# A change to a kernel

A Trainium2 kernel in raw Bass. Each change is traced through the code before it is run; then its result is given, and at the end why.

## The inputs

From the reference program:

~~~python
kernel_name = 'mk_macaron_d2_jaxref_r8_4e11c7'
~~~

The reference program's inputs, by name, type and shape:

~~~text
L0_attn_hidden_states: float32 [1, 1024, 512]
L0_attn_w_qkv: float32 [768, 512]
L0_attn_b_qkv: float32 [768]
L0_attn_w_dense: float32 [512, 512]
L0_attn_b_dense: float32 [512]
L0_ffn_gate_w: float32 [16, 512]
L0_ffn_bias: float32 [16]
L0_ffn_Wg: float32 [16, 256, 512]
L0_ffn_Wu: float32 [16, 256, 512]
L0_ffn_Wd: float32 [16, 512, 256]
L0_ffn_Sg: float32 [256, 512]
L0_ffn_Su: float32 [256, 512]
L0_ffn_Sd: float32 [512, 256]
L1_attn_Wqkv: float32 [512, 384]
L1_attn_bqkv: float32 [384]
L1_attn_Wo: float32 [128, 512]
L1_attn_bo: float32 [512]
L1_ffn_up: float32 [16, 32, 128]
L1_ffn_down: float32 [16, 128, 32]
L1_ffn_perm: int32 [512]
~~~

## The kernel

This version passes the check below. Parts that the changes do not touch are left out, as marked.

~~~python
from contextlib import ExitStack
import concourse.bass as bass
from concourse import mybir
ALU = mybir.AluOpType
ACT = mybir.ActivationFunctionType
AX = mybir.AxisListType
F32 = mybir.dt.float32
F32R = mybir.dt.float32r
BF16 = mybir.dt.bfloat16
I32 = mybir.dt.int32
U32 = mybir.dt.uint32
P = 128
S = 1024
H = 512
T = S // P
KT = H // P
CH = 512
NCH = S // CH
EPS = 1e-5
E = 16
# ... lines 21 to 34 left out
ROUTE_COLS = 2 * T - 1 + TOPK + E
# ... lines 36 to 53 left out
    def load_x(self, sp, rows, more=None):
# ... lines 55 to 112 left out
    def __init__(self, sem, name="norm"):
# ... lines 114 to 122 left out
def transpose_tile(m, pe, nm, bank, t, ready=True):
# ... lines 124 to 145 left out
def some(count):
    return not isinstance(count, int) or count > 0
def moe_layer(m, name):
# ... lines 149 to 151 left out
    with ExitStack() as ctx:
        def sb(what, shape, dt=F32):
            return ctx.enter_context(nc.sbuf_tensor(f"{name}_{what}", shape, dt))
        def sem(what):
            return m.semaphore(f"{name}_{what}")
# ... lines 157 to 174 left out
        with ExitStack() as part:
            def sb(what, shape, dt=F32):
                return part.enter_context(nc.sbuf_tensor(f"{name}_{what}", shape, dt))
            def pb(what, shape, dt=F32):
                return part.enter_context(nc.psum_tensor(f"{name}_{what}", shape, dt))
# ... lines 180 to 188 left out
            consts = sb("consts", [P, ROUTE_COLS])
# ... lines 190 to 196 left out
            mask = sb("mask", [P, T, E], BF16)
# ... lines 198 to 201 left out
            before = sb("before", [P, P], BF16)
# ... lines 203 to 206 left out
            first = sb("first", [P, E])
# ... lines 208 to 512 left out
def routed_blocks(m, name, sem, xn_rows, acc_rows, raw, raw_in, load_raw, down_w,
                  silu, z, zt_hi, zt_lo, token_of, expert_of, raw_at, first_of):
    nc = m.nc
    with ExitStack() as ctx:
        def sb(what, shape, dt=F32):
            return ctx.enter_context(nc.sbuf_tensor(f"{name}_{what}", shape, dt))
        def pb(what, shape, dt=F32):
            return ctx.enter_context(nc.psum_tensor(f"{name}_{what}", shape, dt))
# ... lines 521 to 643 left out
        def _(act):
            def step(b, c):
# ... lines 646 to 671 left out
                if there(b + 2):
# ... lines 673 to 675 left out
                    ks, tokens = halves(s)
# ... lines 677 to 684 left out
        def _(dve):
            def step(b, c):
# ... lines 687 to 703 left out
                if there(b + 2):
                    ks, tokens = halves(s)
# ... lines 706 to 714 left out
def butterfly_layer(m, name, out):
# ... lines 716 to 718 left out
    TC = CH // P
    with ExitStack() as ctx:
        def sb(what, shape, dt=F32):
            return ctx.enter_context(nc.sbuf_tensor(f"{name}_{what}", shape, dt))
        def pb(what, shape, dt=F32):
            return ctx.enter_context(nc.psum_tensor(f"{name}_{what}", shape, dt))
        def sem(what):
            return m.semaphore(f"{name}_{what}")
# ... lines 727 to 754 left out
        def _(sp):
            sp.dma_start(perm_row_i[:, :], m.dram["perm"].rearrange("(a h) -> a h", a=1).broadcast_to([P, H])).then_inc(perm_in, 16)
            sp.dma_start(perm_col_i[:, :], m.dram["perm_col"]).then_inc(perm_in, 16)
            sp.dma_start(index_row[:, :], m.dram["index_row"].rearrange("(a h) -> a h", a=1).broadcast_to([P, H])).then_inc(perm_in, 16)
            sp.dma_start(index_col[:, :], m.dram["index_col"]).then_inc(perm_in, 16)
            sp.dma_start(up[:, :, :], m.dram["up"]).then_inc(w_in, 16)
            sp.dma_start(down[:, :, :], m.dram["down"]).then_inc(w_in, 16)
# ... lines 762 to 778 left out
        def _(pe):
# ... lines 780 to 789 left out
            def outputs(n):
# ... lines 791 to 793 left out
                pe.wait_ge(d_lo_done, (t // TC + 1) * KT)
# ... lines 795 to 833 left out
        def _(act):
            for t in range(T):
                hi_tile(m, act, nm, dn[t % 2], t)
            for u in range(UNITS + 1):
# ... lines 838 to 843 left out
                if u >= 1:
                    c, j = divmod(u - 1, KT)
                    act.wait_ge(dn_done, u)
                    nc.scalar.copy(d_hi[:, j, c * CH:(c + 1) * CH], dn[(u - 1) % 2][:, :]).then_inc(d_hi_done, 1)
        @block.vector
        def _(dve):
            def read(n):
# ... lines 851 to 854 left out
                else:
                    t = n - UNITS
                    nc.vector.scalar_tensor_tensor(out=m.x[:, t, :], in0=io[n % 2][:, :], scalar=0.5, in1=m.x[:, t, :],
                                                   op0=ALU.mult, op1=ALU.add).then_inc(io_read, 1)
# ... lines 859 to 868 left out
            for u in range(UNITS + 1):
# ... lines 870 to 872 left out
                if u >= 1:
                    c, j = divmod(u - 1, KT)
                    dve.wait_ge(d_hi_done, u)
                    nc.vector.tensor_tensor(d_lo[:, j, c * CH:(c + 1) * CH], dn[(u - 1) % 2][:, :],
                                            d_hi[:, j, c * CH:(c + 1) * CH].bitcast(F32), ALU.subtract).then_inc(d_lo_done, 1)
            for n in range(UNITS + TC, UNITS + T):
                read(n)
def full_attention_layer(m, name):
# ... lines 881 to 883 left out
    with ExitStack() as ctx:
        def sb(what, shape, dt=F32):
            return ctx.enter_context(nc.sbuf_tensor(f"{name}_{what}", shape, dt))
        def pb(what, shape, dt=F32):
            return ctx.enter_context(nc.psum_tensor(f"{name}_{what}", shape, dt))
        def sem(what):
            return m.semaphore(f"{name}_{what}")
# ... lines 891 to 903 left out
        top = sb("top", [P, T])
# ... lines 905 to 907 left out
        prob = [sb(f"prob{s}", [P, S]) for s in range(2)]
# ... lines 909 to 912 left out
        sc = [pb(f"sc{s}", [P, S]) for s in range(2)]
# ... lines 914 to 920 left out
        sc_done, top_done, bias_done, prob_done = sem("sc_done"), sem("top_done"), sem("bias_done"), sem("prob_done")
        pt_done, pt_hi_done, pt_lo_done = sem("pt_done"), sem("pt_hi_done"), sem("pt_lo_done")
        inv_done = sem("inv_done")
        TC = CH // P
# ... lines 925 to 927 left out
        def _(sp):
            sp.dma_start(w_raw[:, :, :], m.dram["w1_qkv"]).then_inc(w_in, 16)
            sp.dma_start(wo_raw[:, :], m.dram["w1_out"]).then_inc(w_in, 16)
            sp.dma_start(b_qkv[:, :], m.dram["b1_qkv"]).then_inc(b_in, 16)
            sp.dma_start(b_out[:, :], m.dram["b1_out"].rearrange("(a h) -> a h", a=1).broadcast_to([P, H])).then_inc(b_in, 16)
            m.clear_stale(sp)
        @block.gpsimd
        def _(pool):
            rstd_gpsimd(m, pool, nm)
            pool.wait_ge(w_half, 2)
            nc.gpsimd.tensor_tensor(w_lo[:, :, :], w_raw[:, :, :], w_hi[:, :, :].bitcast(F32), ALU.subtract).then_inc(w_ready, 1)
            nc.gpsimd.tensor_tensor(wo_lo[:, :], wo_raw[:, :], wo_hi[:, :].bitcast(F32), ALU.subtract).then_inc(w_ready, 1)
# ... lines 940 to 944 left out
        def _(pe):
# ... lines 946 to 956 left out
            def scores(t):
# ... lines 958 to 964 left out
                last.then_inc(sc_done, 1)
# ... lines 966 to 973 left out
            def attend(c):
                pe.wait_ge(pt_lo_done, NCH * TC * (c + 1))
# ... lines 976 to 1001 left out
        def _(act):
            for t in range(T):
                hi_tile(m, act, nm, sc[t % 2][:, 0:CH], t)
                if t == 1:
                    act.wait_ge(w_in, 32)
                    nc.scalar.copy(w_hi[:, :, :], w_raw[:, :, :]).then_inc(w_half, 1)
                if t == 2:
                    nc.scalar.copy(wo_hi[:, :], wo_raw[:, :]).then_inc(w_half, 1)
# ... lines 1010 to 1024 left out
            def upper(t):
                for c in range(NCH):
                    act.wait_ge(pt_done, NCH * t + c + 1)
                    nc.scalar.copy(pt_hi[:, c * TC:(c + 1) * TC, t * P:(t + 1) * P],
                                   pt[:, c * CH:(c + 1) * CH].rearrange("p (k c) -> p k c", k=TC)).then_inc(pt_hi_done, 1)
            act.wait_ge(vt_done, 1)
            nc.scalar.copy(v_hi[:, :], pt[:, :]).then_inc(v_hi_done, 1)
# ... lines 1032 to 1036 left out
            for c in range(NCH):
                act.wait_ge(pj_done, PROJ + c + 1)
                nc.scalar.copy(o_hi[:, c * CH:(c + 1) * CH], pj[c][:, :]).then_inc(o_hi_done, 1)
        @block.vector
        def _(dve):
            normalise_vector(m, dve, nm, lambda t: lo_tile(m, dve, nm, sc[t % 2][:, 0:CH], t))
            for u in range(2 * NCH):
# ... lines 1044 to 1046 left out
                nc.vector.scalar_tensor_tensor(out=qk_lo[a][:, cols], in0=pj[u % 2][:, :], scalar=b_qkv[:, a:a + 1],
                                               in1=qk_hi[a][:, cols].bitcast(F32), op0=ALU.add, op1=ALU.subtract).then_inc(qk_read, 1)
            def maximum(t):
                dve.wait_ge(sc_done, t + 1)
                nc.vector.tensor_reduce(top[:, t:t + 1], sc[t % 2][:, :], AX.X, ALU.max).then_inc(top_done, 1)
                dve.wait_ge(top_done, t + 1)
                nc.vector.tensor_scalar(bias[:, t:t + 1], top[:, t:t + 1], -SCALE, None, ALU.mult).then_inc(bias_done, 1)
            def lower(t):
                cols = slice(t * P, (t + 1) * P)
                for c in range(NCH):
                    dve.wait_ge(pt_hi_done, NCH * t + c + 1)
                    keys = slice(c * TC, (c + 1) * TC)
                    nc.vector.tensor_tensor(pt_lo[:, keys, cols], pt[:, c * CH:(c + 1) * CH].rearrange("p (k c) -> p k c", k=TC),
                                            pt_hi[:, keys, cols].bitcast(F32), ALU.subtract).then_inc(pt_lo_done, 1)
            maximum(0)
            dve.wait_ge(v_hi_done, 1)
            nc.vector.tensor_tensor(v_lo[:, :], pt[:, :], v_hi[:, :].bitcast(F32), ALU.subtract).then_inc(v_lo_done, 1)
# ... lines 1064 to 1069 left out
            for c in range(NCH):
                dve.wait_ge(o_hi_done, c + 1)
                cols = slice(c * CH, (c + 1) * CH)
                nc.vector.tensor_tensor(o_lo[:, cols], pj[c][:, :], o_hi[:, cols].bitcast(F32), ALU.subtract).then_inc(o_read, 1)
            dve.wait_ge(inv_done, 1)
            dve.wait_ge(x_biased, 1)
            for t in range(T):
                dve.wait_ge(pj_done, PROJ + NCH + t + 1)
                nc.vector.scalar_tensor_tensor(out=m.x[:, t, :], in0=pj[t % 2][:, :], scalar=inv_total[:, t:t + 1],
                                               in1=m.x[:, t, :], op0=ALU.mult, op1=ALU.add).then_inc(x_done, 1)
                next_stats(m, dve, x_done, t + 1, t)
def causal_attention_layer(m, name):
    nc = m.nc
    HD, KV, QPK = 16, 8, 4
# ... lines 1084 to 1086 left out
    Q_PART = (0, 0, 1, 0, 1, 2)
    K_PART = (0, 1, 0, 2, 1, 0)
    STACK = len(Q_PART) * HD
    MROWS = 3
    with ExitStack() as outer:
        def sem(what):
            return m.semaphore(f"{name}_{what}")
        parts_dram = nc.dram_tensor(f"{name}_parts", [3, QK_ROWS, S], BF16, kind="Internal").ap()
        v_all = outer.enter_context(nc.sbuf_tensor(f"{name}_v_all", [P, T, KV, 2 * HD], F32))
        ks = outer.enter_context(nc.sbuf_tensor(f"{name}_ks", [P, KV * S], BF16))
        with ExitStack() as ctx:
            def sb(what, shape, dt=F32):
                return ctx.enter_context(nc.sbuf_tensor(f"{name}_{what}", shape, dt))
            def pb(what, shape, dt=F32):
                return ctx.enter_context(nc.psum_tensor(f"{name}_{what}", shape, dt))
# ... lines 1102 to 1134 left out
            with nc.Block() as block:
                @block.sync
                def _(sp):
                    sp.dma_start(w_raw[:, :, :], m.dram["w_qkv"]).then_inc(w_in, 16)
                    sp.dma_start(swap_raw[:, :], m.dram["swap"]).then_inc(w_in, 16)
                    sp.dma_start(b_qkv[:, :], m.dram["b_qkv"]).then_inc(c_in, 16)
                    sp.dma_start(cos[:, :], m.dram["cos"]).then_inc(c_in, 16)
                    sp.dma_start(sin[:, :], m.dram["sin"]).then_inc(c_in, 16)
# ... lines 1143 to 1153 left out
                def _(pool):
                    rstd_gpsimd(m, pool, nm)
                    nc.gpsimd.memset(v_all[:, :, :, :], 0.0).then_inc(v_init, 1)
                    for k in range(KT):
                        pool.wait_ge(w_half, k + 1)
                        nc.gpsimd.tensor_tensor(w_lo[:, k, :], w_raw[:, k, :], w_hi[:, k, :].bitcast(F32),
                                                ALU.subtract).then_inc(w_ready, 1)
                    pool.wait_ge(v_init, 1)
                    nc.gpsimd.memset(v_all[:, :, :, HD:HD + 1], 1.0).then_inc(v_init, 1)
                    pool.wait_ge(v_init, 2)
                    nc.gpsimd.memset(ks[STACK:STACK + MROWS, :], 1.0).then_inc(v_init, 1)
                    pool.wait_ge(v_init, 3)
                    for n in range(UNITS + 3):
# ... lines 1167 to 1173 left out
                        if n - 2 in number:
# ... lines 1175 to 1178 left out
                            nc.gpsimd.tensor_tensor(rest[r % 2][:, :], turned[r % 2][:, :], part[r % NPB][:, 0, :],
                                                    ALU.subtract).then_inc(rest_done, 1)
                @block.tensor
                def _(pe):
# ... lines 1183 to 1187 left out
                    for n in range(UNITS + 1):
# ... lines 1189 to 1206 left out
                        elif n == V_UNITS[1]:
                            pe.wait_ge(v_read, NCH)
                            for t in range(T):
                                last = nc.tensor.transpose(xp[t * P // CH][:, t * P % CH:t * P % CH + P],
                                                           vt[:, t * P:(t + 1) * P], m.ident[:, :])
                            last.then_inc(vt_done, 1)
                @block.scalar
                def _(act):
                    for t in range(T):
                        hi_tile(m, act, nm, xp[t % 2], t)
                        if 1 <= t <= KT:
                            if t == 1:
                                act.wait_ge(w_in, 32)
                            nc.scalar.copy(w_hi[:, t - 1, :], w_raw[:, t - 1, :]).then_inc(w_half, 1)
                    nc.scalar.copy(swap[:, :], swap_raw[:, :]).then_inc(w_half, 1)
                    act.wait_ge(c_in, 48)
                    for n in range(UNITS + 4):
# ... lines 1224 to 1235 left out
                        if n - 2 in number:
# ... lines 1237 to 1240 left out
                            nc.scalar.copy(part[r % NPB][:, 0, :], turned[r % 2][:, :]).then_inc(p1_done, 1)
                        if n - 3 in number:
                            r = number[n - 3]
                            act.wait_ge(rest_done, r + 1)
                            nc.scalar.copy(part[r % NPB][:, 1, :], rest[r % 2][:, :]).then_inc(p2_done, 1)
                @block.vector
                def _(dve):
                    normalise_vector(m, dve, nm, lambda t: lo_tile(m, dve, nm, xp[t % 2], t))
                    dve.wait_ge(c_in, 48)
                    for n in range(UNITS + 4):
                        j, c = divmod(n, NCH)
                        cols = slice(c * CH, (c + 1) * CH)
                        if n in number:
                            r = number[n]
                            dve.wait_ge(hi_done, r + 1)
                            nc.vector.scalar_tensor_tensor(out=q_lo[r % 2][:, :], in0=pj[n % 2][:, :], scalar=b_qkv[:, j:j + 1],
                                                           in1=q_hi[r % 2][:, :].bitcast(F32), op0=ALU.add,
                                                           op1=ALU.subtract).then_inc(lo_done, 1)
                            if r >= 2:
                                dve.wait_ge(turned_done, r - 1)
                            nc.vector.scalar_tensor_tensor(out=with_cos[r % 2][:, :], in0=pj[n % 2][:, :],
                                                           scalar=b_qkv[:, j:j + 1], in1=cos[:, cols], op0=ALU.add,
                                                           op1=ALU.mult).then_inc(cos_done, 1)
                        if n - 1 in number:
# ... lines 1265 to 1267 left out
                            nc.vector.tensor_tensor(with_sin[r % 2][:, :], rot[r % 2][:, :], sin[:, c * CH:(c + 1) * CH],
                                                    ALU.mult).then_inc(sin_done, 1)
                        if n - 3 in number:
                            r = number[n - 3]
                            dve.wait_ge(p2_done, r + 1)
                            nc.vector.tensor_tensor(part[r % NPB][:, 2, :], rest[r % 2][:, :], part[r % NPB][:, 1, :],
                                                    ALU.subtract).then_inc(p3_done, 1)
                        if n == V_UNITS[1] + 1:
                            dve.wait_ge(vt_done, 1)
                            dve.wait_ge(v_init, 2)
                            for c in range(NCH):
                                nc.vector.tensor_copy(v_all[:, c * (CH // P):(c + 1) * (CH // P), :, 0:HD],
                                                      xp[c][:, :].rearrange("p (t g d) -> p t g d", t=CH // P, g=KV)).then_inc(v_done, 1)
        with ExitStack() as ctx:
            def sb(what, shape, dt=F32):
                return ctx.enter_context(nc.sbuf_tensor(f"{name}_{what}", shape, dt))
            def pb(what, shape, dt=F32):
                return ctx.enter_context(nc.psum_tensor(f"{name}_{what}", shape, dt))
            BANKS = 3
            QG = QPK * S
# ... lines 1288 to 1296 stand in the diff
            best = sb("best", [P, TC, QPK])
            neg = sb("neg", [P, TC, QPK])
            left = sb("left", [P, TC, QPK])
            neg_parts = [sb(f"neg_parts{h}", [P, TC, MROWS, QPK], BF16) for h in range(NCH)]
            neg_turned = [sb(f"neg_turned{h}", [MROWS * QPK, CH], BF16) for h in range(NCH)]
            prob = [sb(f"prob{s}", [P, QPK, CH]) for s in range(2)]
            out_t = sb("out_t", [P, CH])
            inv = sb("inv", [P, TC, QPK])
            sc = [pb(f"sc{s}", [P, CH]) for s in range(BANKS)]
            mx = [pb(f"mx{s}", [P, CH]) for s in range(BANKS)]
            po = pb("po", [P, CH])
            small = pb("small", [P, 2 * CH], BF16)
            small_f = small[:, :].bitcast(F32)
            c_in2, consts, stack_in, first_q_in = sem("c_in2"), sem("consts"), sem("stack_in"), sem("first_q_in")
            mx_done, mx_read, neg_chain, neg_done, neg_turn, neg_read = (
# ... lines 1312 to 1317 stand in the diff
            HALF0 = sum(t < TC for t, _, _ in MAX_UNITS)
            STEPS = [(0, kb) for kb in range(TC)] + [(1, half * TC + kb) for kb in range(TC) for half in range(2)]
# ... lines 1320 to 1326 stand in the diff
                def _(sp):
                    def load(g):
                        for a in range(len(Q_PART)):
                            rows = slice(a * HD, (a + 1) * HD)
                            sp.dma_start(ks[rows, bass.ds(g * S, S)],
                                         parts_dram[K_PART[a], bass.ds(g * HD, HD), :]).then_inc(stack_in, 16)
                            sp.dma_start(qs[rows, bass.ds(g * QG, QG)].rearrange("d (h s) -> d h s", h=QPK),
                                         parts_dram[Q_PART[a], bass.ds(g * (QPK * HD) + KV * HD, QPK * HD), :].rearrange(
                                             "(h d) s -> d h s", h=QPK)).then_inc(stack_in, 16)
                    for a in range(len(Q_PART)):
                        sp.dma_start(ks[a * HD:(a + 1) * HD, 0:S], parts_dram[K_PART[a], 0:HD, :]).then_inc(stack_in, 16)
                    with sp.Fori(1, KV) as g:
                        sp.wait_ge(stack_in, g * (16 * LOADS) - 16 * LOADS // 2)
# ... lines 1340 to 1345 stand in the diff
                            pool.dma_start(qs[STACK + a:STACK + a + 1, bass.ds(gn * QG, QG)].rearrange(
                                "a (h s) -> a h s", h=QPK)[:, :, h * CH:(h + 1) * CH],
                                neg_turned[h][a * QPK:(a + 1) * QPK, :]).then_inc(neg_in[h], 16)
                    def values(g):
# ... lines 1350 to 1365 stand in the diff
                        t, kc, h = MAX_UNITS[i]
                        mu = gn * NMU + i
                        if i == 0:
                            pe.wait_ge(stack_in, gn * (16 * LOADS) + 16 * LOADS // 2)
                            if isinstance(gn, int):
                                pe.wait_ge(first_q_in, 16 * LOADS // 2)
                        if some(mu - (BANKS - 1)):
                            pe.wait_ge(mx_read, mu - (BANKS - 1))
                        w = min(CH, (t + 1) * P - kc * CH)
                        diagonal = t * P < (kc + 1) * CH
                        at = gn * QG + (h * S + t * P)
                        last = nc.tensor.matmul(mx[i % BANKS][:, 0:w], qs[0:STACK, bass.ds(at, P)],
                                                ks[0:STACK, bass.ds(gn * S + kc * CH, w)], start=True, stop=not diagonal)
                        if diagonal:
                            last = nc.tensor.matmul(mx[i % BANKS][:, w - P:w], ident[:, :], mask_qk[:, :], start=False, stop=True)
                        last.then_inc(mx_done, 1)
                    def turn_maxima(gn, h):
                        pe.wait_ge(neg_done, gn * NCH + h + 1)
                        if not isinstance(gn, int) or gn * NCH + h >= 1:
                            pe.wait_ge(neg_read, gn * NCH + h)
                        for u in range(TC):
                            last = nc.tensor.transpose(small[0:MROWS * QPK, u * P:(u + 1) * P],
                                                       neg_parts[h][:, u, :, :].rearrange("p a h -> p (a h)"), ident[:, :])
                        last.then_inc(neg_turn, 1)
                    def scores(g, u, h):
# ... lines 1391 to 1407 stand in the diff
                            pe.wait_ge(po_read, g * NCH + (c + 1))
                        o = max(0, kb * P - c * CH)
                        for h in range(QPK):
                            last = nc.tensor.matmul(po[2 * HD * h:2 * HD * (h + 1), o:CH], v_now[:, kb, :],
                                                    prob[u % 2][:, h, o:CH], start=(kb == 0), stop=(kb == (c + 1) * TC - 1))
                        last.then_inc(pv_done, 1)
                    def turn_output(g, c):
                        pe.wait_ge(po_read, g * NCH + (c + 2))
                        for u in range(TC):
                            last = nc.tensor.transpose(small_f[:, u * P:(u + 1) * P], out_t[:, u * P:(u + 1) * P], m.ident[:, :])
                        last.then_inc(out_turn, 1)
                    def group(g, first, more):
                        for u in range(NS):
                            if u == 0 or u == C0:
                                pe.wait_ge(neg_in[STEPS[u][0]], g * (16 * MROWS) + 16 * MROWS)
                            for h in range(QPK):
                                scores(g, u, h)
                                if more:
                                    maximum(g + 1, UPS * u + h)
                                if h == 2 and u >= 1:
# ... lines 1428 to 1437 stand in the diff
                                pe.wait_ge(ctx_done, g * NCH + 1)
                                turn_maxima(g + 1, 0)
                            if u == C0 + 4:
                                if more:
                                    pe.wait_ge(neg_read, g * NCH + NCH + 1)
# ... lines 1443 to 1449 stand in the diff
                            turn_maxima(0, 0)
                    turn_maxima(0, 1)
                    group(0, True, True)
                    with pe.Fori(1, KV - 1) as g:
                        group(g, False, True)
                    group(KV - 1, False, False)
                    values(KV - 1, NS - 1)
                    pe.wait_ge(ctx_done, KV * NCH)
                    turn_output(KV - 1, 1)
                @block.scalar
                def _(act):
                    def read_maxima(gn, h):
                        act.wait_ge(neg_turn, gn * NCH + h + 1)
# ... lines 1463 to 1468 stand in the diff
                            o = max(0, kb * P - c * CH)
                            if some(g * NS + u):
                                act.wait_ge(pv_done, g * NS + u)
                            for h in range(QPK):
# ... lines 1473 to 1483 stand in the diff
                                          "(h d) s -> d h s", h=QPK)).then_inc(first_q_in, 16)
                    nc.scalar.activation(warm[:, :], m.ident[0:1, 0:1], ACT.Exp).then_inc(exp_done, BANKS)
                    for h in range(NCH):
                        read_maxima(0, h)
                    group(0, True, True)
# ... lines 1489 to 1531 stand in the diff
                        nc.vector.reciprocal(inv[:, :, :], o[:, :, :, HD]).then_inc(inv_done, 1)
                        dve.wait_ge(inv_done, g * NCH + c + 1)
                        nc.vector.tensor_tensor(m.xn[:, c * TC:(c + 1) * TC, bass.ds(g * (QPK * HD), QPK * HD)].rearrange(
                            "p t (h d) -> p t h d", h=QPK), o[:, :, :, 0:HD],
                            inv[:, :, :].unsqueeze(3).broadcast_to([P, TC, QPK, HD]), ALU.mult).then_inc(ctx_done, 1)
# ... lines 1537 to 1574 stand in the diff
                return ctx.enter_context(nc.sbuf_tensor(f"{name}_{what}", shape, dt))
            def pb(what, shape, dt=F32):
                return ctx.enter_context(nc.psum_tensor(f"{name}_{what}", shape, dt))
            wd_raw = sb("wd_raw", [P, KT, H])
            wd_hi = sb("wd_hi", [P, KT, H], F32R)
            wd_lo = sb("wd_lo", [P, KT, H], F32R)
            b_out = sb("b_out", [P, H])
            xp = [pb(f"xpd{s}", [P, CH]) for s in range(2)]
            yp = [pb(f"yp{s}", [P, CH]) for s in range(2)]
            cm = NormSems(sem, "ctx")
            wd_in, wd_half, wd_ready, x_biased, y_done, x_done = (
                sem("wd_in"), sem("wd_half"), sem("wd_ready"), sem("x_biased"), sem("y_done"), sem("x_done"))
            with nc.Block() as block:
                @block.sync
                def _(sp):
                    sp.dma_start(wd_raw[:, :, :], m.dram["w_dense"]).then_inc(wd_in, 16)
                    sp.dma_start(b_out[:, :], m.dram["b_dense"].rearrange("(a h) -> a h", a=1).broadcast_to([P, H])).then_inc(wd_in, 16)
                @block.gpsimd
                def _(pool):
                    pool.wait_ge(wd_half, 1)
                    nc.gpsimd.tensor_tensor(wd_lo[:, :, :], wd_raw[:, :, :], wd_hi[:, :, :].bitcast(F32),
                                            ALU.subtract).then_inc(wd_ready, 1)
# ... lines 1597 to 1611 left out
                def _(act):
# ... lines 1613 to 1615 left out
                    nc.scalar.copy(wd_hi[:, :, :], wd_raw[:, :, :]).then_inc(wd_half, 1)
# ... lines 1617 to 1627 left out
def program(nc, m_in, out, stages):
# ... lines 1629 to 1634 left out
    m.dram = m_in
    layers = {"moe": moe_layer, "causal": causal_attention_layer, "full": full_attention_layer}
    with ExitStack() as ctx:
        def sb(what, shape, dt=F32):
            return ctx.enter_context(nc.sbuf_tensor(what, shape, dt))
# ... lines 1640 to 1643 left out
        m.ident = sb("ident", [P, P])
# ... lines 1645 to 1654 left out
        with nc.Block() as block:
# ... lines 1656 to 1660 left out
            def _(sp):
                sp.dma_start(m.ident[:, :], m.dram["identity"]).then_inc(ident_in, 16)
                m.load_x(sp, m.dram["hidden"])
                sp.wait_ge(ident_in, 16)
        m.have_stats = False
        for n, stage in enumerate(stages):
# ... lines 1667 to 1673 left out
def layout(inputs):
    import numpy as np
    f = np.ascontiguousarray
    i = {k: np.asarray(v) for k, v in inputs.items()}
# ... lines 1678 to 1681 left out
    gate = np.concatenate([i["L0_ffn_Sg"][None], i["L0_ffn_Wg"]])
    up = np.concatenate([i["L0_ffn_Su"][None], i["L0_ffn_Wu"]])
    down = np.concatenate([i["L0_ffn_Sd"][None], i["L0_ffn_Wd"]])
    gu = np.concatenate([gate, up], axis=1).transpose(0, 2, 1)
    d["w_gu"] = f(gu.reshape(NE, KT, P, 2 * FI).transpose(0, 2, 1, 3).reshape(NE, P, GU_COLS))
    d["w_down"] = f(down.transpose(0, 2, 1).reshape(NE, IT, P, H).transpose(0, 2, 1, 3).reshape(NE, P, IT * H))
    router = np.zeros((H, P), np.float32)
# ... lines 1689 to 1694 left out
    w = np.concatenate([w[:, qpk].reshape(-1, H), w[:, :qpk].reshape(-1, H), w[:, qpk + 1].reshape(-1, H)])
    b = np.concatenate([b[:, qpk].reshape(-1), b[:, :qpk].reshape(-1), b[:, qpk + 1].reshape(-1)])
# ... lines 1697 to 1706 left out
    d["b1_qkv"] = f(i["L1_attn_bqkv"].reshape(-1, P).T)
    d["b1_out"] = f(i["L1_attn_bo"])
    d["identity"] = np.eye(P, dtype=np.float32)
    lower = (np.arange(E)[None, :] < np.arange(E)[:, None]).astype(np.float32)
    d["tie"] = f(np.broadcast_to(lower.reshape(1, -1), (P, E * E)))
    raw_at = np.arange(E) % RAW * W_COLS
    d["route"] = np.concatenate([P * np.arange(1, T), P * np.arange(T) - S, np.arange(TOPK),
                                 np.diff(raw_at, prepend=0)]).astype(np.float32)
    d["index_row"] = np.arange(H, dtype=np.float32)
    d["index_col"] = f(np.arange(H, dtype=np.float32).reshape(KT, P).T)
    inv_freq = np.float32(1) / np.power(np.float32(1e6), np.arange(0, hd, 2, dtype=np.float32) / np.float32(hd))
    angle = inv_freq.astype(np.float32)[:, None] * np.arange(S, dtype=np.float32)[None, :]
    d["cos"] = f(np.tile(np.cos(angle), (2 * P // hd, 1)).astype(np.float32))
    d["sin"] = f(np.tile(np.sin(angle), (2 * P // hd, 1)).astype(np.float32))
    swap = np.zeros((P, P), np.float32)
    for o in range(P):
        if o % hd < hd // 2:
            swap[o + hd // 2, o] = -1
        else:
# ... lines 1726 to 1732 stand in the diff
    import concourse.bacc as _bacc
    from concourse import mybir as _mybir
    from concourse.bass_utils import run_bass_kernel_spmd as _run
    nc = _bacc.Bacc("TRN2", target_bir_lowering=False, num_devices=1)
    arrays, aps = {}, {}
    for name, a in layout(inputs).items():
        arrays[f"in_{name}"] = a
        aps[name] = nc.dram_tensor(f"in_{name}", a.shape, _mybir.dt.from_np(a.dtype), kind="ExternalInput").ap()
    out = nc.dram_tensor("out", (S, H), _mybir.dt.from_np(_np.dtype("float32")), kind="ExternalOutput").ap()
    program(nc, aps, out, STAGES)
    r = _run(nc, [arrays], core_ids=[0])
    return r.results[0]["out"].reshape(1, S, H)
~~~

## The check

Each version is built for the chip and then run in the instruction-level simulator with its race detector on. The run must end, and the outputs must be finite and agree with the reference within bounds. A version can fail by a data race, a semaphore race, a deadlock, NaN or inf, wrong values, a read of memory that it has not written, or a refusal by the build. The simulator fills memory that was never written with NaN and refuses most reads of bytes that still belong to an earlier tile. The race detector takes semaphore waits and drains, with what follows from them, as order. Queue order serves between TensorE's matmuls and transposes, except in the row-tile case below; on another engine it does not order a compute instruction's write after an earlier compute instruction's read, whatever the distance. It also counts as data races, when nothing orders them, two engines on one PSUM bank and 32-partition quadrant, reads included; two matmuls from different row tiles of one tiling mode into one bank and quadrant; and two Pool instructions in which different Q7 cores both read or both write the same 16 partitions, the cores being counted from each operand's start partition. A wait on an engine's compute instruction covers its earlier compute instructions. Most reads of SBUF or PSUM bytes last written under another tensor's name are refused, padding included.

## Change 1, to the kernel above

~~~diff
--- before.py
+++ after.py
@@ -1288,9 +1288,8 @@
             TC = CH // P
             qs = sb("qs", [P, HEADS * S], BF16)
             v_now = sb("v_now", [P, T, 2 * HD])
-            masks = sb("masks", [P, 2, P])
+            later = sb("later", [P, P])
             mask_qk = sb("mask_qk", [P, P], BF16)
-            mask_kq = sb("mask_kq", [P, P], BF16)
             ident = sb("ident", [P, P], BF16)
             warm = sb("warm", [1, 1])
             top = sb("top", [P, NCH, T, QPK])
@@ -1312,6 +1311,7 @@
                 sem("mx_done"), sem("mx_read"), sem("neg_chain"), sem("neg_done"), sem("neg_turn"), sem("neg_read"))
             neg_in = [m.gpsimd_dma_semaphore(f"neg_in{h}", KV * MROWS * 16)[0] for h in range(NCH)]
             sc_done, exp_done, v_ready, pv_done = sem("sc_done"), sem("exp_done"), sem("v_ready"), sem("pv_done")
+            masked, best_done = sem("masked"), sem("best_done")
             po_read, out_turn, inv_done, ctx_done = sem("po_read"), sem("out_turn"), sem("inv_done"), sem("ctx_done")
             MAX_UNITS = [(t, kc, h) for t in range(T) for h in range(QPK) for kc in range(t * P // CH + 1)]
             NMU = len(MAX_UNITS)
@@ -1320,7 +1320,8 @@
             NS = len(STEPS)
             UPS = NMU // NS
             C0 = TC
-            NEG_OPS = (4, 5)
+            NEG_OPS = (4, 4)
+            DIAGONAL = [u for u, (c, kb) in enumerate(STEPS) if kb >= c * TC]
             LOADS = 2 * len(Q_PART)
             with nc.Block() as block:
                 @block.sync
@@ -1340,6 +1341,31 @@
                         load(g)
                 @block.gpsimd
                 def _(pool):
+                    def split_maxima(gn, h):
+                        base = gn * sum(NEG_OPS) + sum(NEG_OPS[:h])
+                        k = 0
+                        if h:
+                            pool.wait_ge(best_done, gn + 1)
+                            source = best[:, :, :]
+                        else:
+                            pool.wait_ge(mx_read, gn * NMU + HALF0)
+                            source = top[:, 0, 0:TC, :]
+                        nc.gpsimd.tensor_scalar(neg[:, :, :], source, -1.0, None, ALU.mult).then_inc(neg_chain, 1)
+                        k += 1
+                        pool.wait_ge(neg_chain, base + k)
+                        if some(gn * NCH + h - 1):
+                            pool.wait_ge(neg_turn, gn * NCH + h - 1)
+                        nc.gpsimd.tensor_copy(neg_parts[h][:, :, 0, :], neg[:, :, :]).then_inc(neg_chain, 1)
+                        k += 1
+                        pool.wait_ge(neg_chain, base + k)
+                        nc.gpsimd.tensor_tensor(left[:, :, :], neg[:, :, :], neg_parts[h][:, :, 0, :], ALU.subtract).then_inc(neg_chain, 1)
+                        k += 1
+                        pool.wait_ge(neg_chain, base + k)
+                        nc.gpsimd.tensor_copy(neg_parts[h][:, :, 1, :], left[:, :, :]).then_inc(neg_chain, 1)
+                        k += 1
+                        pool.wait_ge(neg_chain, base + k)
+                        nc.gpsimd.tensor_tensor(neg_parts[h][:, :, 2, :], left[:, :, :], neg_parts[h][:, :, 1, :],
+                                                ALU.subtract).then_inc(neg_done, 1)
                     def put_maxima(gn, h):
                         pool.wait_ge(neg_read, gn * NCH + h + 1)
                         for a in range(MROWS):
@@ -1350,16 +1376,33 @@
                         pool.wait_ge(pv_done, g * NS + 1)
                         nc.gpsimd.tensor_copy(v_now[:, :, :], v_all[:, :, bass.ds(g, 1), :].rearrange(
                             "p t a d -> p t (a d)")).then_inc(v_ready, 1)
-                    for h in range(NCH):
-                        put_maxima(0, h)
-                    values(0)
-                    put_maxima(1, 0)
+                    def mask(g, u):
+                        c, kb = STEPS[u]
+                        o = kb * P - c * CH
+                        pool.wait_ge(exp_done, g * (NS * QPK) + ((u + 1) * QPK + BANKS))
+                        nc.gpsimd.affine_select(prob[u % 2][:, :, o:o + P], prob[u % 2][:, :, o:o + P], [[0, QPK], [1, P]],
+                                                ALU.is_ge, 0.0, base=0, channel_multiplier=-1).then_inc(masked, 1)
+                    def group(g, first, more):
+                        if not first:
+                            split_maxima(g, 1)
+                        values(g)
+                        for u in range(NS):
+                            if u in DIAGONAL:
+                                mask(g, u)
+                            if u == 1 and not first:
+                                put_maxima(g, 1)
+                            if u == C0 - 1 and more:
+                                split_maxima(g + 1, 0)
+                            if u == C0 + 2 and more:
+                                put_maxima(g + 1, 0)
+                    split_maxima(0, 0)
+                    put_maxima(0, 0)
+                    split_maxima(0, 1)
+                    put_maxima(0, 1)
+                    group(0, True, True)
                     with pool.Fori(1, KV - 1) as g:
-                        values(g)
-                        put_maxima(g, 1)
-                        put_maxima(g + 1, 0)
-                    values(KV - 1)
-                    put_maxima(KV - 1, 1)
+                        group(g, False, True)
+                    group(KV - 1, False, False)
                 @block.tensor
                 def _(pe):
                     def maximum(gn, i):
@@ -1391,17 +1434,16 @@
                         c, kb = STEPS[u]
                         pe.wait_ge(exp_done, g * (NS * QPK) + (u * QPK + h + 1))
                         o = max(0, kb * P - c * CH)
-                        diagonal = kb * P >= c * CH
                         b = (u * QPK + h) % BANKS
-                        nc_last = nc.tensor.matmul(sc[b][:, o:CH], ks[0:STACK + MROWS, bass.ds(g * S + kb * P, P)],
-                                                   qs[0:STACK + MROWS, bass.ds(g * QG + (h * S + c * CH + o), CH - o)],
-                                                   start=True, stop=not diagonal)
-                        if diagonal:
-                            nc_last = nc.tensor.matmul(sc[b][:, o:o + P], ident[:, :], mask_kq[:, :], start=False, stop=True)
-                        nc_last.then_inc(sc_done, 1)
+                        nc.tensor.matmul(sc[b][:, o:CH], ks[0:STACK + MROWS, bass.ds(g * S + kb * P, P)],
+                                         qs[0:STACK + MROWS, bass.ds(g * QG + (h * S + c * CH + o), CH - o)],
+                                         start=True, stop=True).then_inc(sc_done, 1)
                     def values(g, u):
                         c, kb = STEPS[u]
-                        pe.wait_ge(exp_done, g * (NS * QPK) + ((u + 1) * QPK + BANKS))
+                        if u in DIAGONAL:
+                            pe.wait_ge(masked, g * len(DIAGONAL) + (DIAGONAL.index(u) + 1))
+                        else:
+                            pe.wait_ge(exp_done, g * (NS * QPK) + ((u + 1) * QPK + BANKS))
                         if u == 0:
                             pe.wait_ge(v_ready, g + 1)
                         if kb == 0:
@@ -1428,10 +1470,10 @@
                                     values(g, u - 1)
                                 elif h == 2 and not first:
                                     values(g - 1, NS - 1)
-                            if u == 0 and not first:
+                            if u == 1 and not first:
                                 pe.wait_ge(ctx_done, g * NCH)
                                 turn_maxima(g, 1)
-                            if u == 1 and not first:
+                            if u == 2 and not first:
                                 pe.wait_ge(neg_read, g * NCH + 2)
                                 turn_output(g - 1, 1)
                             if u == C0 + 1 and more:
@@ -1443,7 +1485,7 @@
                                 turn_output(g, 0)
                     pe.sem_inc(pv_done, 1)
                     pe.sem_inc(out_turn, 1)
-                    pe.wait_ge(consts, 3)
+                    pe.wait_ge(consts, 2)
                     for i in range(NMU):
                         maximum(0, i)
                         if i == HALF0 + 1:
@@ -1463,6 +1505,10 @@
                         if not isinstance(gn, int) or gn:
                             act.wait_ge(neg_in[h], gn * (16 * MROWS))
                         nc.scalar.copy(neg_turned[h][:, :], small[0:MROWS * QPK, 0:CH]).then_inc(neg_read, 1)
+                    def read_output(g, c):
+                        act.wait_ge(pv_done, g * NS + ((C0, NS)[c] + 1))
+                        act.wait_ge(out_turn, g * NCH + (c + 1))
+                        nc.scalar.copy(out_t[:, :], po[:, :]).then_inc(po_read, 1)
                     def group(g, first, more):
                         for u in range(NS):
                             c, kb = STEPS[u]
@@ -1473,11 +1519,15 @@
                                 act.wait_ge(sc_done, g * (NS * QPK) + (u * QPK + h + 1))
                                 nc.scalar.activation(prob[u % 2][:, h, o:CH], sc[(u * QPK + h) % BANKS][:, o:CH], ACT.Exp,
                                                      scale=SCALE).then_inc(exp_done, 1)
-                                if u == 1 and h == 0 and not first:
+                                if u == 2 and h == 0 and not first:
                                     read_maxima(g, 1)
+                            if u == 0 and not first:
+                                read_output(g - 1, 1)
+                            if u == C0:
+                                read_output(g, 0)
                             if u == C0 + 2 and more:
                                 read_maxima(g + 1, 0)
-                    act.dma_start(masks[:, :, :], m.dram["masks"]).then_inc(c_in2, 16)
+                    act.dma_start(later[:, :], m.dram["later"]).then_inc(c_in2, 16)
                     for a in range(len(Q_PART)):
                         act.dma_start(qs[a * HD:(a + 1) * HD, 0:QG].rearrange("d (h s) -> d h s", h=QPK),
                                       parts_dram[Q_PART[a], KV * HD:KV * HD + QPK * HD, :].rearrange(
@@ -1489,43 +1539,21 @@
                     with act.Fori(1, KV - 1) as g:
                         group(g, False, True)
                     group(KV - 1, False, False)
+                    read_output(KV - 1, 1)
                 @block.vector
                 def _(dve):
                     def maximum(gn, i):
                         t, kc, h = MAX_UNITS[i]
                         w = min(CH, (t + 1) * P - kc * CH)
+                        if i == 0 and some(gn):
+                            dve.wait_ge(neg_done, gn * NCH - 1)
+                        if i == HALF0 and some(gn):
+                            dve.wait_ge(neg_done, gn * NCH)
                         dve.wait_ge(mx_done, gn * NMU + (i + 1))
                         nc.vector.tensor_reduce(top[:, kc, t, h:h + 1], mx[i % BANKS][:, 0:w], AX.X, ALU.max).then_inc(mx_read, 1)
-                    def split_maxima(gn, h, units):
-                        base = gn * sum(NEG_OPS) + sum(NEG_OPS[:h])
-                        dve.wait_ge(mx_read, gn * NMU + units)
-                        k = 0
-                        source = top[:, 0, 0:TC, :]
-                        if h:
-                            nc.vector.tensor_tensor(best[:, :, :], top[:, 0, TC:T, :], top[:, 1, TC:T, :], ALU.max).then_inc(neg_chain, 1)
-                            k += 1
-                            dve.wait_ge(neg_chain, base + k)
-                            source = best[:, :, :]
-                        nc.vector.tensor_scalar(neg[:, :, :], source, -1.0, None, ALU.mult).then_inc(neg_chain, 1)
-                        k += 1
-                        dve.wait_ge(neg_chain, base + k)
-                        if some(gn * NCH + h - 1):
-                            dve.wait_ge(neg_turn, gn * NCH + h - 1)
-                        nc.vector.tensor_copy(neg_parts[h][:, :, 0, :], neg[:, :, :]).then_inc(neg_chain, 1)
-                        k += 1
-                        dve.wait_ge(neg_chain, base + k)
-                        nc.vector.tensor_tensor(left[:, :, :], neg[:, :, :], neg_parts[h][:, :, 0, :], ALU.subtract).then_inc(neg_chain, 1)
-                        k += 1
-                        dve.wait_ge(neg_chain, base + k)
-                        nc.vector.tensor_copy(neg_parts[h][:, :, 1, :], left[:, :, :]).then_inc(neg_chain, 1)
-                        k += 1
-                        dve.wait_ge(neg_chain, base + k)
-                        nc.vector.tensor_tensor(neg_parts[h][:, :, 2, :], left[:, :, :], neg_parts[h][:, :, 1, :],
-                                                ALU.subtract).then_inc(neg_done, 1)
-                    def read_output(g, c):
-                        dve.wait_ge(pv_done, g * NS + ((C0, NS)[c] + 1))
-                        dve.wait_ge(out_turn, g * NCH + (c + 1))
-                        nc.vector.tensor_copy(out_t[:, :], po[:, :]).then_inc(po_read, 1)
+                    def later_best(gn):
+                        dve.wait_ge(mx_read, gn * NMU + NMU)
+                        nc.vector.tensor_tensor(best[:, :, :], top[:, 0, TC:T, :], top[:, 1, TC:T, :], ALU.max).then_inc(best_done, 1)
                     def normalise(g, c):
                         dve.wait_ge(out_turn, g * NCH + (c + 2))
                         o = small_f.rearrange("p (t h d) -> p t h d", t=TC, h=QPK)
@@ -1537,38 +1565,26 @@
                     def group(g, first, more):
                         for u in range(NS):
                             if more:
-                                for i in range(UPS - 1):
+                                for i in range(UPS):
                                     maximum(g + 1, UPS * u + i)
-                            if u == 0 and not first:
-                                read_output(g - 1, 1)
-                            if u == 2 and not first:
+                            if u == 3 and not first:
                                 normalise(g - 1, 1)
-                            if u == C0:
-                                read_output(g, 0)
-                            if more:
-                                maximum(g + 1, UPS * u + UPS - 1)
-                                if UPS * (u + 1) == HALF0:
-                                    split_maxima(g + 1, 0, HALF0)
                             if u == C0 + 5:
                                 normalise(g, 0)
                         if more:
-                            split_maxima(g + 1, 1, NMU)
+                            later_best(g + 1)
                     dve.sem_inc(po_read, 1)
                     dve.sem_inc(ctx_done, 1)
                     dve.wait_ge(c_in2, 16)
-                    nc.vector.tensor_copy(mask_qk[:, :], masks[:, 0, :]).then_inc(consts, 1)
-                    nc.vector.tensor_copy(mask_kq[:, :], masks[:, 1, :]).then_inc(consts, 1)
+                    nc.vector.tensor_copy(mask_qk[:, :], later[:, :]).then_inc(consts, 1)
                     nc.vector.tensor_copy(ident[:, :], m.ident[:, :]).then_inc(consts, 1)
                     for i in range(NMU):
                         maximum(0, i)
-                        if i + 1 == HALF0:
-                            split_maxima(0, 0, HALF0)
-                    split_maxima(0, 1, NMU)
+                    later_best(0)
                     group(0, True, True)
                     with dve.Fori(1, KV - 1) as g:
                         group(g, False, True)
                     group(KV - 1, False, False)
-                    read_output(KV - 1, 1)
                     normalise(KV - 1, 1)
         with ExitStack() as ctx:
             def sb(what, shape, dt=F32):
@@ -1726,7 +1742,7 @@
             swap[o - hd // 2, o] = 1
     d["swap"] = swap
     later = np.where(np.arange(P)[None, :] > np.arange(P)[:, None], np.float32(-1e30), np.float32(0))
-    d["masks"] = f(np.stack([later, later.T], axis=1).astype(np.float32))
+    d["later"] = f(later)
     return d
 def kernel(**inputs):
     import numpy as _np
~~~

### Trace

1. The hunks, in order.
- Buffers: `masks` [P,2,P] and `mask_kq` go, and `later` [P,P] F32 comes. SBUF use shrinks.
- Semaphores `masked` and `best_done` are new. `NEG_OPS` becomes (4, 4), and `DIAGONAL` is new.
- Pool gains `split_maxima`, `mask` (an in-place `affine_select` on `prob`) and a `group` loop.
- PE: `scores` loses the mask matmul, `values` waits on `masked`, two small-bank turns move one step later, and `consts` goes from 3 to 2.
- ACT: `read_output` (po to out_t) arrives, and `read_maxima(g,1)` moves to u=2.
- DVE: it loses the splits and `read_output`, and gains `later_best` and two `neg_done` waits.
- Host: `d["masks"]` becomes `d["later"]`.

2. Constants. TC=4, C0=4. STEPS is (0,0..3), then (1,0),(1,4),(1,1),(1,5),(1,2),(1,6),(1,3),(1,7), so NS=12. NMU = 16+32 = 48, UPS=4 and HALF0=16. DIAGONAL = [0,1,2,3,5,7,9,11], eight entries.

3. `later`. The DMA raises `c_in2` to 16, DVE waits for 16 and copies to `mask_qk`, then copies ident; `consts` reaches 2 and PE waits for 2. later[p,j] is -1e30 for j>p, which is the former slot 0 of `masks`. `mask_kq` has no printed reader left.

4. Is the select the right triangle? The expression is j - p with `is_ge`, keeping query j at or after key p. Partition p is key kb*P+p, and column o+j is query c*CH+o+j = kb*P+j. The head step is 0. The fill is 0.0, which matches a masked exp. Above the diagonal the exp is now unshielded until the select replaces it; overflow would need a scaled gap near 88 over the causal maximum. Nothing printed suggests such sizes, and those elements are replaced before PE reads them. The operands are SBUF F32, legal for GpSimd.

5. Does anything read or overwrite `prob` around the mask? Pool waits exp_done >= 48g+4(u+1)+3; the warm activation gives 3, so all four heads of step u are written. PE `values` waits masked 8g+index+1: g=0,u=0 gives 1; g=3,u=5 gives 29; g=7,u=11 gives 64. ACT's rewrite of the slot at u+2 waits pv_done >= 12g+u+2. With the initial 1 that covers values(g,u), which itself waited for the mask. At u=0 of group g, pv_done 12g covers values(g-1,10). Ordered everywhere.

6. `neg_chain` counts. Each split increments it 4 times, with its fifth instruction on `neg_done`. Bases are 8gn+4h: (0,0) 0, (0,1) 4, (1,0) 8, (7,1) 60. Pool's order is (0,0),(0,1),(1,0),(1,1), so they agree. Every dependent Pool step has a wait.

7. Does the next split overwrite `left` while the last read of it is still running? That read increments only `neg_done`. Between any two splits stands a `put_maxima`, waiting neg_read; ACT waited neg_turn there, and PE waited neg_done. So put(0,0) covers split(0,0), put(0,1) covers split(0,1), put(1,0) at u=6 covers split(1,0), and put(1,1) at u=1 covers split(1,1). `neg_parts[h]` is guarded by neg_turn >= 2gn+h-1, the turn of (gn-1,h). Closed.

8. `top` and `best` now cross engines. Pool reads the lower half after mx_read 48gn+16. DVE rewrites it at i=0 after neg_done 2gn-1, which is split(gn-1,0). The upper half is rewritten at i=16 after neg_done 2gn; Pool's split(gn-1,1) waited best_done, so DVE's own earlier read in `later_best` is covered too. The rewrite of `best` comes after that same wait. `later_best` waits mx_read 48gn+48 before reading.

9. `po` and `out_t` on ACT. read_output(g,0) waits pv_done 12g+5: initial 1 plus four values. values(g,4) at PE u=5 waits po_read 2g+2, which that copy supplies. read_output(g-1,1) waits pv_done 12g+1, and values(g,0) waits po_read 2g+1. out_t is rewritten only after out_turn 2g+c+1, the previous turn. PE and ACT never meet on po's bank.

10. `po_read` now has two incrementing engines: `dve.sem_inc(po_read, 1)` and ACT. Can ACT's increment meet the wait for 1? ACT's first needs pv_done 5, so PE's values(0,0) has already passed po_read >= 1, which only DVE can supply. The increments are ordered through that wait; no semaphore race.

11. The bank of `small`, middle group. PE at the end of u=1 waits ctx_done 2g (normalise(g-1,0)) and neg_read 2g+1, then turns maxima (g,1). ACT reads it at u=2, h=0. PE at the end of u=2 waits neg_read 2g+2, then turns output (g-1,1). DVE normalises at u=3 on out_turn 2g+1. PE at u=5 waits ctx_done 2g+1, which is that normalise. ACT reads at u=6, PE waits neg_read 2g+3 at u=8, and DVE normalises at u=9. Each access is separated.

12. Deadlock, start-up. Pool split(0,0) needs mx_read 16; PE turns at i=17 after neg_done 1; ACT reads; Pool puts, then waits best_done 1, which needs only PE and DVE finishing 48 units. PE's turn_maxima(0,1) needs neg_done 2, which follows. ACT reads both before its group. Closes.

13. Deadlock, steady state. Pool opens with split(g,1), needing best_done g+1 from the end of DVE's previous group. values(g) needs pv_done 12g+1, issued by PE at u=0, h=2 after mask(g-1,11), already done. put(g,1) at Pool u=1 needs ACT's u=2, h=0: that needs values(g,0), whose mask and v_ready are done, and PE's turn at u=1. Mask 2 is only needed at PE u=3. split(g+1,0) at u=3 needs maxima 0..15, which DVE takes before its normalise at u=3. put(g+1,0) at u=6 needs ACT's end of u=6; PE by then needs masks no later than 5. No cycle.

14. Last group and tail. No splits remain. PE's values(7,11) needs masked 64, then ctx_done 16 = 1+14+1. turn_output(7,1) needs po_read 17, given by ACT's trailing read on pv_done 97. DVE's last normalise needs out_turn 17. All reachable.

15. `neg_in` sharing: put(g+1,0) follows PE's turn at u=5 of group g, after PE's u=0 wait on `neg_in[0]`. put(g+1,1) follows PE's turn in group g+1, after its u=4 wait in group g. Rounds do not mix. In this block Pool's compute operands all start at partition 0, so the Q7 cores keep their own partitions, as the Trainium skill's GPSIMD page describes.

16. Forecast. No fault was found. The riskiest new access is Pool's in-place write of `prob` between ACT's exp and PE's read; `pe.wait_ge(masked, ...)` with the exp_done wait in `mask` closes it, and ACT's pv_done wait closes the reuse. The version is expected to pass.

Verdict before the run: it passes the check (chance of passing: 85 in 100).

### Result

The version failed with a data race.

~~~text
PsumBankConflict: PSUM bank conflict (core 0): PE WRITE(causal1_small) and the earlier DVE READ(causal1_small) both use PSUM bank 7, partitions 0-31, and nothing orders them: the earlier instruction is DVE instruction #901 and engine PE is only synchronized with DVE instructions through #899.
Prior Instruction I-7588 : DVE TensorTensor wait:S[causal1_inv_done]>=14 out=[dt.float32@xn_set+2432:[[4096, 128], [512, 4], [1, 64]]] in=[dt.float32@causal1_small_set:[[512, 128], [32, 16], [1, 16]], dt.float32@causal1_inv_set:[[16, 128], [1, 16], [0, 16]]] op=AluOpType.mult  update:S[causal1_ctx_done]++1
Current Instruction I-6555 :  PE Matmult wait:S[causal1_po_read]>=16 out=[dt.float32@causal1_small_set:[[512, 128], [1, 128]]] in=[dt.float32@ident_set:[[128, 128], [1, 128]], dt.float32@causal1_out_t_set:[[512, 128], [1, 128]]] start_tensor_calc=True stop_tensor_calc=True is_transpose=True tile_size=(128, 128) tile_position=(0, 0) 
~~~

## Trying a fix

The message names PE's write of `small` under `po_read` >= 16, which is `turn_output(7, 0)`, and DVE's earlier read after `inv_done` >= 14, the multiply of `normalise(6, 1)`. At `u == C0 + 4` the wait on `neg_read` exists only under `if more:`, and so does the turn at `C0 + 1` with its `ctx_done` wait. In group 7 only `po_read` remains. Before the change DVE raised it in `read_output(g, 0)`, after `normalise(g - 1, 1)`; moving the copy to ACT removed that order. A repair must make PE wait for `normalise(6, 1)`: `ctx_done` >= 1+14 = 15 = `g * NCH + 1`. An `else` beside the `neg_read` wait supplies it just where it is missing and keeps the copy on ACT. The other printed turns into `small` retain such waits.

~~~diff
--- before.py
+++ after.py
@@ -1483,4 +1483,6 @@
                                 if more:
                                     pe.wait_ge(neg_read, g * NCH + NCH + 1)
+                                else:
+                                    pe.wait_ge(ctx_done, g * NCH + 1)
                                 turn_output(g, 0)
                     pe.sem_inc(pv_done, 1)
~~~

The wait for 15 covers DVE's multiply, and through `out_turn` it also orders the next reciprocal's rewrite of `inv`. It cannot deadlock: `normalise(6, 1)` needs `turn_output(6, 1)`, issued by PE at u=2 of group 7, six steps earlier. All `ctx_done` increments come from DVE. The remaining risk is a second fault later in the tail or in the final values; the tail's `ctx_done` >= 16 and `po_read` >= 17 counts agree. Chance of passing: 90 in 100.

The patched version passed the check.

The run confirms that the added order, with PE waiting for `ctx_done` >= 15 before `turn_output(7, 0)`, ends the conflict, and that no second fault lay behind it for the check; the patched version was not run on a chip. The patch cures the fault and keeps the copy on ACT. It gives up only the freedom of PE to start that turn before `normalise(6, 1)` ends. The printed code shows no other place to mend.

## Why change 1 failed

The deciding rule comes from the check: two engines on one PSUM bank and quadrant need an order between them. Before the change, DVE's own `po_read` increment supplied it in every group, because a wait on an engine's compute instruction covers that engine's earlier compute instructions. The Trainium skill's PSUM page makes real overlap a `PSUM_COLLISION`. Whether the two would overlap on a chip, with PE steps 3 to 8 lying between, is not run.

The trace in hindsight. Step 11 holds for the "middle group" it names, but it stopped there, ended with "Each access is separated" and never followed the bank of `small` through the last group. Its chain relied on PE at u=5 waiting `ctx_done` 2g+1, and that wait stands under `if u == C0 + 1 and more:`. Step 14 visited the last group but counted only whether waits could be reached, and did not ask what orders `turn_output(7, 0)` after `normalise(6, 1)`.

The printed code showed it: `group(KV - 1, False, False)` drops the waits guarded by `more`. Step 9 had noted that ACT supplies `po_read`, and step 10 that two engines raise it, but neither asked which DVE reads the old increment had covered. The semaphore values in steps 11 and 14 are right. Step 14's "No splits remain" is false, though it is not the fault: Pool opens its last group with `split_maxima(7, 1)`, because `first` is False there. Step 16's finding of no fault falls with that gap in steps 11 and 14, which the patched version fills with one wait.

To carry over. When an instruction that raises a semaphore moves to another engine, list what each wait on it used to cover on the old engine, and recheck those pairs in every trip, the first and the last included, where waits under `first` or `more` may be absent.
